# A change to a kernel

A Trainium2 kernel in raw Bass. Each change is traced through the code before it is run; then its result is given, and at the end why.

## The inputs

The reference program's inputs, by name, type and shape:

~~~text
x: float32 [64, 64, 128]
ctx_1024: float32 [64, 64, 128]
g_xattn: float32 [1]
g_ffn: float32 [1]
L0_xattn_ln1_g: float32 [128]
L0_xattn_ln1_b: float32 [128]
L0_xattn_ln2_g: float32 [128]
L0_xattn_ln2_b: float32 [128]
L0_xattn_Wq: float32 [128, 128]
L0_xattn_Wk: float32 [128, 128]
L0_xattn_Wv: float32 [128, 128]
L0_xattn_Wfc: float32 [128, 128]
L0_ffn_Wg: float32 [128, 8]
L0_ffn_Ws1: float32 [128, 256]
L0_ffn_Ws3: float32 [128, 256]
L0_ffn_Ws2: float32 [256, 128]
L0_ffn_We1: float32 [8, 128, 256]
L0_ffn_We3: float32 [8, 128, 256]
L0_ffn_We2: float32 [8, 256, 128]
~~~

## The kernel

This version passes the check below. Parts that the changes do not touch are left out, as marked.

~~~python
from contextlib import ExitStack
import concourse.bass as bass
from concourse import mybir
ALU = mybir.AluOpType
ACT = mybir.ActivationFunctionType
AX_X = mybir.AxisListType.X
F32 = mybir.dt.float32
F32R = mybir.dt.float32r
I32 = mybir.dt.int32
P = 128
EPS = 1e-5
def gated_attention_and_experts(nc, x, ctx_in, g_xattn, g_ffn, ln1_g, ln1_b, ln2_g, ln2_b,
                                wq, wk, wv, wfc, wg, ws1, ws3, ws2, we1, we3, we2, out, w_dram):
    B, L, D = x.shape
    E, _, F = we1.shape
    HEADS = 16
    HD = D // HEADS
    SCALE = float(HD) ** -0.5
    NT = B * L // P
    HG = HEADS // 4
    CG = HG * HD
    NE = E + 1
    FH = F // P
    CH = 4
    NC = NT // CH
    CT = CH * P
    UP = 2 * F
    EW = UP + FH * D
    WALL = NE * EW
    WSL = 2 * P
    SPLITS = WALL // WSL
    WS_FROM = 4
    CLEARED_FIRST = 9
    T = B * L
    ROWS = CT
    HALF = ROWS // 2
    FULLS = 12
    HALVES = 7
    DYN = FULLS + HALVES
    SLOTS = E + DYN
    JMAX = T // ROWS
    STARTS = 2 * E + 1
    HIGHEST = E - 1
    TS = T + HALF
    XROWS = E * TS + ROWS
    XW = D + 2
    NOWHERE = 1000.0
    LARGEST = 1e38
    ZROWS = 8
    YROWS = 2 * T + SLOTS * ROWS
    XALL = -(-XROWS // (P * ZROWS)) * P * ZROWS
    WBUF = 5
    OWN = 3
    XT = 3
    YBUF = 4
    RING = 6
    XBUF = 4
    SHARED = NC
    BEFORE = SHARED - 2
    LB = 4
    MVS = 4 * LB
    UNITS = SHARED + SLOTS
    GROUPS = [(0, 8), (8, 16), (16, 24), (24, 32)]
    NG = len(GROUPS)
    QW = 4 * HD
    QT = D // QW
    NHP = HEADS // 2
    assert B % 2 == 0 and L == 64 and D == P and WALL % WSL == 0 and T % ROWS == 0 and NT == 32
# ... lines 69 to 72 left out
    xs = nc.dram_tensor("expert_rows", (XALL, XW), F32).ap()
    ys = nc.dram_tensor("token_sums", (YROWS, D), F32).ap()
    with ExitStack() as stack:
        def sb(name, shape, dt=F32):
            return stack.enter_context(nc.sbuf_tensor(name, shape, dt))
        def sem(name):
            return stack.enter_context(nc.semaphore(name))
        x_sb = sb("x_sb", [P, NT, D])
        c_sb = sb("c_sb", [P, NT, XW])
# ... lines 82 to 84 left out
        xT_hi = sb("xT_hi", [P, NC, CT], F32R)
        xT_lo = sb("xT_lo", [P, NC, CT], F32R)
# ... lines 87 to 133 left out
        GT = max(z - a for a, z in GROUPS)
# ... lines 135 to 138 left out
        carry = sb("carry", [P, NG + 1, E])
        pos = sb("pos", [P, 2, NT], I32)
        ones = sb("ones", [P, P])
# ... lines 142 to 144 left out
        more_than = sb("more_than", [P, 2, E, JMAX])
# ... lines 146 to 158 left out
        key_step = sb("key_step", [P, STARTS])
        place_at = sb("place_at", [P, DYN])
        slot_e = sb("slot_e", [P, DYN])
        slot_late = sb("slot_late", [P, DYN])
        slot_at = sb("slot_at", [P, DYN])
        slot_w = sb("slot_w", [P, DYN], I32)
        slot_row = sb("slot_row", [P, DYN], I32)
# ... lines 166 to 177 left out
        got2 = xT_lo[:, :, :].bitcast(F32).rearrange("p c (k d) -> p (c k) d", d=D)
        h_hi = sb("h_hi", [P, 2 * FH, CT], F32R)
        h_lo = sb("h_lo", [P, 2 * FH, CT], F32R)
        x_spare = {low: (xT_lo if low else xT_hi)[:, XT:BEFORE, :].rearrange("p c t -> p (c t)") for low in (False, True)}
        def by_tile(v):
            return v.rearrange("p (t e) -> p t e", e=E)
        ps = stack.enter_context(nc.psum_tensor("ps", [P, 8, 512], F32))
# ... lines 185 to 197 left out
        p_totals = ps[:, 7, 2 * D + 64:2 * D + 64 + E]
# ... lines 199 to 250 left out
        g_ready = sem("g_ready")
# ... lines 252 to 254 left out
        y_ready = sem("y_ready")
# ... lines 256 to 260 left out
        counted = sem("counted")
        ranked = sem("ranked")
        pos_ready = sem("pos_ready")
        totals_ready = sem("totals_ready")
        slots_ready = sem("slots_ready")
        scattered = sem("scattered")
        wbuf_in = [sem(f"wbuf{i}_in") for i in range(WBUF)]
        xrows_in = [sem(f"xrows{i}_in") for i in range(XBUF)]
        rows_turned = sem("rows_turned")
        rows_hi = sem("rows_hi")
# ... lines 271 to 284 left out
        FIRST, LAST = -3, NT + 5
        def attention_steps(step, first):
            for t in range(FIRST, LAST + 1):
                step(t, t % 2)
                if t == NT:
                    first()
        def expert_units(unit):
            for n in range(UNITS):
                unit(n)
        def within(i):
            return not isinstance(i, int) or 0 <= i < NT
        def reused(i, n=2):
            return not isinstance(i, int) or i >= n
        def up_bank(q, which):
            return 2 * (1 - q % 2) + which
        def slot_of(n):
            return n - BEFORE if BEFORE <= n < BEFORE + SLOTS else None
        def chunk_of(n):
            return n if n < BEFORE else n - SLOTS
        def expert_of(s):
            return s if s < HIGHEST else HIGHEST if s == SLOTS - 1 else None
        def found_of(s):
            return s - HIGHEST if HIGHEST <= s < SLOTS - 1 else None
        def groups_of(s):
            d = found_of(s)
            return CH if d is not None and d < FULLS else CH // 2
        def columns(n):
            s = slot_of(n)
            return CT if s is None else groups_of(s) * P
        def pieces(n):
            return columns(n) * FH // CT
        FIRST_PIECE = [0]
        for n in range(UNITS):
            FIRST_PIECE.append(FIRST_PIECE[n] + pieces(n))
        UNIT_OF = [n for n in range(UNITS) for _ in range(pieces(n))]
        def pieces_of(n):
            return range(FIRST_PIECE[n], FIRST_PIECE[n + 1])
        def lead(n):
            return 0 if n < 0 else UNIT_OF[min(FIRST_PIECE[n + 1] + 1, len(UNIT_OF) - 1)]
        def raised_in(n):
            return range(lead(n - 1) + 1, lead(n) + 1)
        def in_piece(n, f):
            return slice(0, CT) if pieces(n) == FH else slice(f * HALF, (f + 1) * HALF)
        def piece_of(n, f):
            return FIRST_PIECE[n] + min(f, pieces(n) - 1)
        def stores(s):
            return 16 * sum(groups_of(r) for r in range(s % YBUF, s, YBUF))
        def all_stores(m, but=0):
            return 16 * sum(groups_of(r) for r in range(m, SLOTS - but, YBUF))
        def yrows(s):
            return (yrows_a if s % YBUF < 2 else yrows_b)[:, s % 2, 0:groups_of(s) * P]
        def wbuf(b, low):
            if b < OWN:
                return (wbuf_lo if low else wbuf_hi)[:, b, :]
            return x_spare[low][:, (b - OWN) * EW:(b - OWN + 1) * EW]
        def w_of(n, low):
            s = slot_of(n)
            if s is not None and found_of(s) is not None:
                return wbuf(found_of(s) % WBUF, low)
            e = E if s is None else expert_of(s)
            return (w_lo if low else w_hi)[:, e * EW:(e + 1) * EW]
        def w_up(n, low, which, f):
            at = which * F + f * P
            return w_of(n, low)[:, at:at + P]
        def w_down(n, low, f):
            at = UP + f * D
            return w_of(n, low)[:, at:at + D]
        def x_chunk(n):
            return chunk_of(n) if slot_of(n) is None else slot_of(n) % XT
        def xT_tile(t, i):
            flat = t[:, :, :].rearrange("p c t -> p (c t)")
            return flat[:, i * P:(i + 1) * P] if isinstance(i, int) else flat[:, bass.ts(i, P)]
        def splits(t):
            return range(max(2 * (t - WS_FROM), 0), min(2 * (t - WS_FROM) + 2, SPLITS))
        def w_slice(j):
            return slice(j * WSL, (j + 1) * WSL)
        GATE_STEP = [14, 22, 30, None]
        COUNT_STEP = [16, 24, 32, None]
        RANK_STEP = [17, 25, 33, None]
        TAIL_UNIT = 0
        TURN_FROM = 1
        def turned_in(n):
            if n < BEFORE - 1:
                return []
            later = [u for u in raised_in(n + 1) if slot_of(u) is not None] if n + 1 < UNITS else []
            return list(raised_in(n)) + later if n == BEFORE - 1 else later
        def scatter_tiles(t):
            if 18 <= t < NT:
                return range(t - 18, t - 17)
            return {NT: [14], NT + 1: [15], NT + 2: [16], NT + 3: [17], NT + 4: [18], NT + 5: [19]}.get(t, [])
        def x2_bank(t):
            return p_x2 if t <= NT else p_x2_turn if t == NT + 1 else p_x2_late
        IN_FROM = [0, 4, 8, 20]
        def stats_tiles(t):
            if t < 2:
                return {-2: [4, 5], -1: [6, 7], 0: [8, 9], 1: [10, 11]}.get(t, [])
            return [t + 10] if t + 10 < NT else []
        @block.sync
        def _(sp):
            for k, (i0, i1) in enumerate(zip(IN_FROM, IN_FROM[1:] + [NT])):
                sp.dma_start(c_sb[:, i0:i1, 0:D], ct[:, i0:i1, :]).then_inc(c_in[k], 16)
                sp.dma_start(x_sb[:, i0:i1, :], xt[:, i0:i1, :]).then_inc(x_in[k], 16)
                if k == 0:
                    sp.wait_ge(small_in, 16 * 7)
                    sp.wait_ge(w_in, 64)
            blocks = xs.rearrange("(n p r) d -> n p (r d)", p=P, r=ZROWS)
            def load_slice(j):
                if j >= RING:
                    sp.wait_ge(w_split, j - RING + 1)
                e, part = divmod(j, 3)
                if part < 2:
                    src = ((we1, we3)[part][e] if e < E else (ws1, ws3)[part])
                    to = w_raw[:, j % RING, :]
                else:
                    src = (we2[e] if e < E else ws2).rearrange("(h f) d -> f h d", f=P)
                    to = w_raw[:, j % RING, :].rearrange("p (h d) -> p h d", h=FH)
                sp.dma_start(to, src).then_inc(w_slice_in[j % RING], 16)
            def clear_rows(n):
                sp.dma_start(blocks[n], zeros[:, :]).then_inc(rows_zero, 16)
            for j in range(SPLITS):
                load_slice(j)
                if j == RING - 1:
                    sp.wait_ge(zeros_set, 2)
                    for n in range(CLEARED_FIRST):
                        clear_rows(n)
# ... lines 410 to 413 left out
            def load_rows(s):
                e, d = expert_of(s), found_of(s)
                at = e * TS if d is None else sp.value_load(slot_row[0:1, d:d + 1], min_val=0, max_val=XROWS - ROWS)
                if s >= XBUF:
                    sp.wait_ge(rows_lo, s - XBUF + 1)
                k = groups_of(s)
                rows = xs[at:at + k * P, :] if d is None else xs[bass.ds(at, k * P), :]
                sp.dma_start(xrows[:, s % XBUF, 0:k, :].rearrange("p k d -> p (k d)"),
                             rows.rearrange("(p r) d -> p (r d)", p=P)).then_inc(xrows_in[s % XBUF], 16)
            def load_weights(d):
                b = d % WBUF
                e = sp.value_load(slot_w[0:1, d:d + 1], min_val=0, max_val=(E - 1) * EW)
                if d >= WBUF:
                    sp.wait_ge(y_ready, BEFORE + HIGHEST + d - WBUF + 1)
                elif d >= OWN:
                    sp.wait_ge(g_ready, FIRST_PIECE[BEFORE])
                for low, of in ((False, w_hi), (True, w_lo)):
                    sp.dma_start(wbuf(b, low).bitcast(F32), of[:, bass.ds(e, EW)].bitcast(F32)).then_inc(wbuf_in[b], 16)
            sp.wait_ge(w_split, SPLITS)
            sp.wait_ge(slots_ready, 1)
            for d in range(OWN):
                load_weights(d)
            sp.wait_ge(scattered, 16 * 2 * NT)
            for s in range(XBUF + 2):
                load_rows(s)
            for d in range(OWN, WBUF):
                load_weights(d)
# ... lines 441 to 444 left out
                    load_weights(found_of(s) + WBUF)
            def load_sums(to, at, landed):
                for c in range(NC):
                    sp.dma_start(to[:, c * CH:(c + 1) * CH, :].rearrange("p t d -> p (t d)"),
                                 ys[at + c * CT:at + (c + 1) * CT, :].rearrange("(p r) d -> p (r d)", p=P)).then_inc(
                                     landed[c], 16)
            sp.wait_ge(rows_lo, SLOTS)
            for m in range(YBUF):
                sp.wait_ge(ys_stored[m], all_stores(m, 1))
            load_sums(got1, 0, got_lower)
            sp.wait_ge(y_ready, UNITS)
            for m in range(YBUF):
                sp.wait_ge(ys_stored[m], all_stores(m))
            load_sums(got2, T, got_higher)
            for c in range(NC):
                o = slice(c * CH, (c + 1) * CH)
                sp.wait_ge(result_ready, c + 1)
                sp.dma_start(ot[:, o, :], x_sb[:, o, :]).then_inc(out_done, 16)
            sp.wait_ge(out_done, 16 * NC)
        @block.gpsimd
        def _(pool):
# ... lines 466 to 476 left out
            pool.wait_ge(mask_step, 3)
            pool.tensor_tensor(head_ab[:, 0:2, :], head_ab[:, 0:2, :], head_ab[:, 2:4, :], ALU.add).then_inc(mask_step, 1)
            pool.wait_ge(mask_step, 4)
            pool.tensor_tensor(head_mask[:, :], head_ab[:, 0, :], head_ab[:, 1, :], ALU.add).then_inc(mask_ready, 1)
            pool.wait_ge(mask_ready, 1)
            pool.iota(order[:, :], [[-1, E]], base=E, channel_multiplier=0,
                      allow_small_or_imprecise_dtypes=True).then_inc(consts_ready, 1)
            pool.memset(minus_half[:, :, :], -0.5)
            pool.memset(eps[:, :, :], EPS).then_inc(scale_step, 1)
            pool.wait_ge(scale_step, 1)
            def tables(part):
# ... lines 488 to 494 left out
                if part == 1:
# ... lines 496 to 504 left out
                    pool.iota(carry[:, 0, :], [[TS // P, E]], base=0, channel_multiplier=0,
                              allow_small_or_imprecise_dtypes=True).then_inc(table_step, 1)
                if part == 2:
                    pool.wait_ge(table_step, 2)
# ... lines 509 to 527 left out
            def scatter(i):
                pool.wait_ge(pos_ready, 1 + [i < z for _, z in GROUPS].index(True))
                if i == 0:
                    pool.wait_ge(rows_zero, 16 * (XALL // (P * ZROWS)))
                for k in range(2):
                    pool.indirect_dma_start(out=xs, out_offset=bass.IndirectOffsetOnAxis(pos[:, k, i:i + 1], 0),
                                            in_=c_sb[:, i, :], in_offset=None).then_inc(scattered, 16)
            def scale_first(k, part):
                o = slice(k * LB % MVS, k * LB % MVS + LB)
                one = scale_in[:, o, 1]
                at = k * SC + 1
                if part == 0:
                    pool.wait_ge(aggr_done, (k + 1) * LB)
                    if k > 0:
                        pool.wait_ge(scale_ready, k)
                    pool.tensor_tensor(var_eps[:, :, :], mv[:, o, :, 1], eps[:, :, :], ALU.add).then_inc(scale_step, 1)
                    pool.wait_ge(scale_step, at + 1)
                    pool.tensor_tensor(one, var_eps[:, :, 1], minus_half[:, :, 1], ALU.pow).then_inc(scale_step, 1)
                if part == 1:
                    pool.wait_ge(scale_step, at + 2)
                    pool.tensor_tensor(var_x[:, :], mv[:, o, 1, 1], one, ALU.mult).then_inc(scale_step, 1)
                    pool.wait_ge(scale_step, at + 3)
                    pool.tensor_tensor(var_x[:, :], var_x[:, :], one, ALU.mult).then_inc(scale_step, 1)
                    pool.wait_ge(scale_step, at + 4)
                    pool.tensor_tensor(var_x[:, :], var_x[:, :], eps[:, :, 0], ALU.add).then_inc(scale_step, 1)
                if part == 2:
                    pool.wait_ge(scale_step, at + 5)
                    pool.tensor_tensor(rstd_b[:, :], var_x[:, :], minus_half[:, :, 0], ALU.pow).then_inc(scale_step, 1)
                    pool.wait_ge(scale_step, at + 6)
                    pool.tensor_tensor(one, rstd_b[:, :], one, ALU.mult).then_inc(scale_step, 1)
                if part == 3:
                    pool.wait_ge(scale_step, at + 7)
                    pool.tensor_tensor(scale_in[:, o, 0], var_eps[:, :, 0], minus_half[:, :, 0],
                                       ALU.pow).then_inc(scale_ready, 1)
            SC = 7
            def step(t, b):
                m = 1 - b
                i = t + 1
# ... lines 566 to 601 left out
            def scatter_sums(n):
                s = slot_of(n)
                pool.wait_ge(y_taken, n + 1)
                for k in range(groups_of(s)):
                    pool.indirect_dma_start(out=ys, out_offset=bass.IndirectOffsetOnAxis(y_at[:, s, k:k + 1], 0),
                                            in_=yrows(s)[:, k * D:(k + 1) * D], in_offset=None).then_inc(
                                                ys_stored[s % YBUF], 16)
            def unit(n):
                if n == TAIL_UNIT:
                    for i in range(20, 24):
                        scatter(i)
                if n == TAIL_UNIT + 1:
                    for i in range(24, 32):
                        scatter(i)
                if n >= TURN_FROM and slot_of(n - 1) is not None:
                    scatter_sums(n - 1)
# ... lines 618 to 622 left out
        def _(act):
# ... lines 624 to 632 left out
            def gate_exponentials(g):
                t0, t1 = GROUPS[g]
                if g > 0:
                    act.wait_ge(pos_ready, g)
                act.wait_ge(logits_ready, t1)
                act.activation(by_tile(gate_tmp[:, 0, 0:(t1 - t0) * E]), p_logit[:, t0:t1, :], ACT.Exp,
                               scale=-1.0).then_inc(gate_exp, 1)
# ... lines 640 to 701 left out
            def silu(n):
                for q in pieces_of(n):
                    act.wait_ge(g_ready, q + 1)
                    if q >= 2:
                        act.wait_ge(h_done, q - 1)
                    else:
                        act.wait_ge(o_ready, NT)
                    act.activation(act_g[:, q % 2, :], ps[:, up_bank(q, 0), :], ACT.Silu).then_inc(silu_done, 1)
            def high(n):
                for q in pieces_of(n):
                    act.wait_ge(h_done, q + 1)
                    if q >= 4:
                        act.wait_ge(y_ready, UNIT_OF[q - 4] + 1)
                    act.activation(h_hi[:, q % 4, :], h[:, q % 2, :], ACT.Copy).then_inc(h_hi_done, 1)
            def high_rows(n):
                act.wait_ge(rows_turned, slot_of(n) + 1)
                act.wait_ge(g_ready, FIRST_PIECE[(x_chunk(n) if slot_of(n) < XT else n - XT) + 1])
                w = columns(n)
                act.activation(xT_hi[:, x_chunk(n), 0:w], ps[:, 7, 0:w], ACT.Copy).then_inc(rows_hi, 1)
            def take_sums(n):
                act.wait_ge(y_ready, n + 1)
                if n >= 2:
                    act.wait_ge(y_turned, n - 1)
                w = columns(n)
                act.activation(yT[:, n % 2, 0:w], ps[:, 4 + n % 2, 0:w], ACT.Copy).then_inc(yT_ready, 1)
            def first():
                silu(0)
                high(0)
            def unit(n):
                if n == TAIL_UNIT:
                    gate_exponentials(NG - 1)
                turned, raised = turned_in(n), raised_in(n)
                if n == BEFORE - 1:
                    take_sums(n)
                for slot in turned:
                    high_rows(slot)
                for one in raised:
                    silu(one)
                for one in raised:
                    high(one)
                if n != BEFORE - 1:
                    take_sums(n)
            def scale_sums():
                for c in range(NC):
                    act.wait_ge(got_lower[c], 16)
                    if c == 0:
                        act.wait_ge(shares_ready, 1)
                    for i in range(c * CH, (c + 1) * CH):
                        last = act.activation(got1[:, i, :], got1[:, i, :], ACT.Copy, scale=top1[:, i:i + 1])
                    last.then_inc(scaled, 1)
# ... lines 752 to 755 left out
        def _(dve):
# ... lines 757 to 763 left out
            def then(instruction):
                count[0] += 1
                instruction.then_inc(route, 1)
                dve.wait_ge(route, count[0])
            def routing(g, part):
# ... lines 769 to 773 left out
                def spread(v):
                    return v.unsqueeze(2).broadcast_to(full)
                def turned(v):
                    return v[:, 0:E * m].rearrange("p (e t) -> p t e", e=E)
                def pick(scores, top, which, picked):
                    then(dve.tensor_tensor(key, scores, spread(top), ALU.is_equal))
                    then(dve.tensor_tensor(key, key, late, ALU.mult))
                    then(dve.tensor_reduce(which, key, AX_X, ALU.max))
                    then(dve.tensor_tensor(picked, key, spread(which), ALU.is_equal))
# ... lines 783 to 807 left out
            def places(g):
                t0, t1 = GROUPS[g]
                tiles, m = slice(t0, t1), t1 - t0
                both = [P, 2, m, E]
                picks = gate_tmp[:, 2:4, 0:m * E].rearrange("p k (t e) -> p k t e", e=E)
                at = gate_tmp[:, 0:2, 0:m * E].rearrange("p k (t e) -> p k t e", e=E)
                dve.wait_ge(ranked, g + 1)
                then(dve.tensor_tensor(at, p_rank[:, 0:E * m].rearrange("p (e t) -> p t e", e=E).unsqueeze(1)
                                       .broadcast_to(both), picks, ALU.mult))
                then(dve.tensor_reduce(place_of[:, :, 0:m], at, AX_X, ALU.add))
                dve.tensor_copy(pos[:, :, tiles], place_of[:, :, 0:m]).then_inc(pos_ready, 1)
            def shares(part):
                if part == 0:
                    dve.reciprocal(top1[:, :], top1[:, :])
                    then(dve.reciprocal(top2[:, :], top2[:, :]))
                    then(dve.tensor_tensor(share[:, :], top1[:, :], top2[:, :], ALU.add))
                if part == 1:
                    then(dve.reciprocal(share[:, :], share[:, :]))
                    then(dve.tensor_scalar(share[:, :], share[:, :], gate3[:, 0:1], None, ALU.mult))
                    then(dve.tensor_tensor(top1[:, :], top1[:, :], share[:, :], ALU.mult))
                if part == 2:
                    dve.tensor_tensor(lower_first[:, :], first_pick[:, :], rank[:, :], ALU.is_gt)
                    then(dve.tensor_tensor(lower_second[:, :], rank[:, :], first_pick[:, :], ALU.is_gt))
                    then(dve.tensor_tensor(top2[:, :], top2[:, :], share[:, :], ALU.mult))
                if part == 3:
                    dve.tensor_tensor(share_tmp[:, 0, :], top1[:, :], lower_first[:, :], ALU.mult)
                    dve.tensor_tensor(share_tmp[:, 1, :], top2[:, :], lower_second[:, :], ALU.mult)
                    dve.tensor_tensor(share_tmp[:, 2, :], top1[:, :], lower_second[:, :], ALU.mult)
                    then(dve.tensor_tensor(share_tmp[:, 3, :], top2[:, :], lower_first[:, :], ALU.mult))
                if part == 4:
                    dve.tensor_tensor(top1[:, :], share_tmp[:, 0, :], share_tmp[:, 1, :], ALU.add)
                    dve.tensor_tensor(top2[:, :], share_tmp[:, 2, :], share_tmp[:, 3, :], ALU.add).then_inc(shares_ready, 1)
            def slot_table():
                def over(v, shape, axis):
                    return v.unsqueeze(axis).broadcast_to(shape)
                dve.wait_ge(totals_ready, 1)
                everyone = [P, 2, E, JMAX]
                then(dve.tensor_tensor(cmp_j[:, :, :, :],
                                       p_totals.unsqueeze(1).unsqueeze(3).broadcast_to(everyone), more_than[:, :, :, :],
                                       ALU.is_gt))
                then(dve.tensor_reduce(blocks_of[:, :, :], cmp_j[:, :, :, :], AX_X, ALU.add))
                then(dve.tensor_tensor(blocks_of[:, 1, :], blocks_of[:, 1, :], blocks_of[:, 0, :], ALU.subtract))
                shape = [P, 2, E + 1, E]
                then(dve.tensor_tensor(cmp_e[:, :, :, :], earlier[:, :, :].unsqueeze(1).broadcast_to(shape),
                                       blocks_of[:, :, :].unsqueeze(2).broadcast_to(shape), ALU.mult))
                then(dve.tensor_reduce(blocks_to[:, :, :], cmp_e[:, :, :, :], AX_X, ALU.add))
                fulls = blocks_to[:, 0, E:E + 1]
                dve.tensor_scalar(start_at[:, 0:E], blocks_to[:, 0, 0:E], 2.0, None, ALU.mult)
                then(dve.scalar_tensor_tensor(out=start_at[:, E:STARTS], in0=fulls.broadcast_to([P, E + 1]), scalar=2.0,
                                              in1=blocks_to[:, 1, :], op0=ALU.mult, op1=ALU.add))
                then(dve.scalar_tensor_tensor(out=key_row[:, 1:1 + STARTS], in0=start_at[:, :], scalar=-float(HALF),
                                              in1=base_row[:, :], op0=ALU.mult, op1=ALU.add))
                odd = key_row[:, 1 + E:1 + 2 * E]
                then(dve.scalar_tensor_tensor(out=odd, in0=blocks_of[:, 0, :], scalar=float(ROWS), in1=odd,
                                              op0=ALU.mult, op1=ALU.add))
                dve.tensor_tensor(key_step[:, :], key_row[:, 1:1 + STARTS], key_row[:, 0:STARTS], ALU.subtract)
                then(dve.scalar_tensor_tensor(out=place_at[:, :], in0=before_it[:, 1, :], scalar=fulls,
                                              in1=before_it[:, 0, :], op0=ALU.min, op1=ALU.add))
                shape = [P, DYN, STARTS]
                then(dve.tensor_tensor(started[:, :, :], over(place_at[:, :], shape, 2), over(start_at[:, :], shape, 1),
                                       ALU.is_ge))
                then(dve.tensor_tensor(weighed[:, :, :], started[:, :, :], over(expert_step[:, :], shape, 1), ALU.mult))
                then(dve.tensor_reduce(slot_e[:, :], weighed[:, :, :], AX_X, ALU.add))
                then(dve.tensor_tensor(weighed[:, :, :], started[:, :, :], over(key_step[:, :], shape, 1), ALU.mult))
                then(dve.tensor_reduce(slot_at[:, :], weighed[:, :, :], AX_X, ALU.add))
                then(dve.tensor_scalar(slot_w[:, :], slot_e[:, :], float(EW), None, ALU.mult))
                then(dve.tensor_scalar(slot_late[:, :], slot_e[:, :], -1.0, float(E), ALU.mult, ALU.add))
                then(dve.scalar_tensor_tensor(out=slot_at[:, :], in0=place_at[:, :], scalar=float(HALF),
                                              in1=slot_at[:, :], op0=ALU.mult, op1=ALU.add))
                dve.tensor_scalar(slot_row[:, :], slot_at[:, :], float(E * TS), None, ALU.min).then_inc(slots_ready, 1)
            def normalise(i, b):
                if within(i):
                    dve.wait_ge(scale_ready, i // LB + 1)
                    if reused(i):
                        dve.wait_ge(norm_turned, i - 1)
                    o = i % MVS
                    dve.tensor_scalar(norm[:, b, 0, :], c_sb[:, i, 0:D], mv[:, o, 0, 0:1], scale_in[:, o, 0:1],
                                      ALU.subtract, ALU.mult)
                    dve.tensor_scalar(norm[:, b, 1, :], x_sb[:, i, :], mv[:, o, 1, 0:1], scale_in[:, o, 1:2],
                                      ALU.subtract, ALU.mult).then_inc(norm_ready, 1)
            def first_stats(tiles):
                for j, i in enumerate(tiles):
                    if i in IN_FROM:
                        dve.wait_ge(c_in[IN_FROM.index(i)], 16)
                        dve.wait_ge(x_in[IN_FROM.index(i)], 16)
                    if i >= 2:
                        dve.wait_ge(aggr_done, i - 1)
                    dve.bn_stats(stats[:, i % 2, 0, :], c_sb[:, i, 0:D])
                    dve.bn_stats(stats[:, i % 2, 1, :], x_sb[:, i, :]).then_inc(stats_done, 1)
            def first_aggregates(tiles):
                for i in tiles:
                    dve.wait_ge(stats_done, i + 1)
                    dve.bn_aggr(mv[:, i % MVS, 0, :], stats[:, i % 2, 0, :])
                    dve.bn_aggr(mv[:, i % MVS, 1, :], stats[:, i % 2, 1, :]).then_inc(aggr_done, 1)
            def step(t, b):
# ... lines 903 to 939 left out
                    dve.wait_ge(fc_ready, i + 1)
                if t in RANK_STEP:
                    places(RANK_STEP.index(t))
                if within(i):
                    if isinstance(i, int) and i == 0:
                        dve.wait_ge(gate_ready, 1)
                    dve.scalar_tensor_tensor(out=x_sb[:, i, :], in0=p_out, scalar=gate[:, 0:1], in1=x_sb[:, i, :],
                                             op0=ALU.mult, op1=ALU.add).then_inc(x2_ready, 1)
                if within(t - 3):
                    dve.wait_ge(stats2_done, t - 2)
# ... lines 950 to 965 left out
                if within(i):
                    dve.wait_ge(aggr2_done, i + 1)
                    dve.tensor_scalar(var2_eps[:, m:m + 1], mv2[:, m, 1:2], EPS, None, ALU.add).then_inc(var2_done, 1)
            def hidden(units):
                raised = [q for n in units for q in pieces_of(n)]
                for q in raised:
                    dve.wait_ge(u_ready, q + 1)
                    dve.wait_ge(silu_done, q + 1)
                    if q >= 2:
                        dve.wait_ge(low_done, q - 1)
                    dve.tensor_tensor(h[:, q % 2, :], ps[:, up_bank(q, 1), :], act_g[:, q % 2, :],
                                      ALU.mult).then_inc(h_done, 1)
                for q in raised:
                    dve.wait_ge(h_hi_done, q + 1)
                    if q >= 4:
                        dve.wait_ge(y_ready, UNIT_OF[q - 4] + 1)
                    dve.tensor_tensor(h_lo[:, q % 4, :], h[:, q % 2, :], h_hi[:, q % 4, :].bitcast(F32),
                                      ALU.subtract).then_inc(low_done, 1)
            def low_rows(n):
                s = slot_of(n)
                k, w = groups_of(s), columns(n)
                dve.wait_ge(xrows_in[s % XBUF], 16 * (s // XBUF + 1))
                if s >= 2:
                    dve.wait_ge(rows_lo, s - 1)
                dve.scalar_tensor_tensor(out=second[:, s % 2, 0:k], in0=xrows[:, s % XBUF, 0:k, D + 1],
                                         scalar=float(E - expert_of(s)) if found_of(s) is None else
                                         slot_late[:, found_of(s):found_of(s) + 1],
                                         in1=xrows[:, s % XBUF, 0:k, D], op0=ALU.not_equal,
                                         op1=ALU.add).then_inc(second_found, 1)
                dve.wait_ge(rows_hi, s + 1)
                c = x_chunk(n)
                dve.tensor_tensor(xT_lo[:, c, 0:w], ps[:, 7, 0:w], xT_hi[:, c, 0:w].bitcast(F32), ALU.subtract)
                dve.wait_ge(second_found, s + 1)
                dve.scalar_tensor_tensor(out=y_at[:, s, 0:k], in0=second[:, s % 2, 0:k], scalar=float(T),
                                         in1=nowhere[:, s, 0:k], op0=ALU.mult, op1=ALU.min).then_inc(rows_lo, 1)
            def add_sums(n):
                dve.wait_ge(y_turned, n + 1)
                s = slot_of(n)
                if s is None:
                    c = chunk_of(n)
                    to = x_sb[:, c * CH:(c + 1) * CH, :].rearrange("p t d -> p (t d)")
                    dve.scalar_tensor_tensor(out=to, in0=ps[:, 6, :], scalar=gate3[:, 0:1], in1=to, op0=ALU.mult,
                                             op1=ALU.add).then_inc(y_taken, 1)
                else:
                    if s >= YBUF:
                        dve.wait_ge(ys_stored[s % YBUF], stores(s))
                    dve.tensor_copy(yrows(s), ps[:, 6, 0:columns(n)]).then_inc(y_taken, 1)
            def unit(n):
# ... lines 1014 to 1018 left out
                    slot_table()
                if TAIL_UNIT + 2 <= n < TAIL_UNIT + 7:
                    shares(n - TAIL_UNIT - 2)
                if n == BEFORE - 1:
                    add_sums(n - 1)
                for slot in turned_in(n):
                    low_rows(slot)
                hidden(raised_in(n))
                if n >= TURN_FROM and n != BEFORE - 1:
                    add_sums(n - 1)
            def combine():
                dve.wait_ge(y_taken, UNITS)
                for c in range(NC):
                    dve.wait_ge(scaled, c + 1)
                    o = slice(c * CH, (c + 1) * CH)
                    dve.tensor_tensor(x_sb[:, o, :], x_sb[:, o, :], got1[:, o, :], ALU.add).then_inc(lower_added, 1)
                dve.wait_ge(shares_ready, 1)
                for c in range(NC):
                    dve.wait_ge(lower_added, c + 1)
                    dve.wait_ge(got_higher[c], 16)
                    for i in range(c * CH, (c + 1) * CH):
                        last = dve.scalar_tensor_tensor(out=x_sb[:, i, :], in0=got2[:, i, :], scalar=top2[:, i:i + 1],
                                                        in1=x_sb[:, i, :], op0=ALU.mult, op1=ALU.add)
                    last.then_inc(result_ready, 1)
            for i in range(0, LB, 2):
                first_stats([i, i + 1])
                first_aggregates([i, i + 1])
            attention_steps(step, lambda: hidden([0]))
            expert_units(unit)
            add_sums(UNITS - 1)
            combine()
        @block.tensor
        def _(pe):
            pe.wait_ge(consts_ready, 1)
            pe.wait_ge(w_in, 64)
            def count_before(g):
                t0, t1 = GROUPS[g]
                m = (t1 - t0) * E
                pe.wait_ge(counted, g + 1)
                pe.matmul(p_rank[:, 0:m], not_before[:, :], chosen[:, 0:m], start=True, stop=False)
                pe.matmul(p_rank[:, 0:m], ones[:, :], so_far[:, 0:m], start=False, stop=False)
                pe.matmul(p_rank[:, 0:m].rearrange("p (e t) -> p e t", e=E), ones[:, :],
                          carry[:, g, :].unsqueeze(2).broadcast_to([P, E, t1 - t0]), start=False,
                          stop=True).then_inc(ranked, 1)
            def step(t, b):
                m = 1 - b
# ... lines 1065 to 1075 left out
                def scores(part, done):
                    for g in range(2):
                        for s in range(2):
                            c = slice(CG * (2 * g + part), CG * (2 * g + part) + CG)
                            o = slice(L * s, L * s + L)
                            last = pe.matmul(ps[o, 2 + g, HG * L * part:HG * L * (part + 1)], qT[c, b, o],
                                             k_mask[c, b, s, :, :].rearrange("p h k -> p (h k)"), start=True, stop=True)
                    last.then_inc(done, 1)
# ... lines 1084 to 1096 left out
                if within(t - 3) or within(t - 6):
                    pe.wait_ge(x2_ready, min(t - 2, NT) if isinstance(t, int) else t - 2)
                i = t - 6
                if within(i):
# ... lines 1101 to 1103 left out
                    pe.matmul(p_logit[:, i, :], xT_f32[:, b, :], wg_raw[:, :], start=True,
                              stop=True).then_inc(logits_ready, 1)
                if t in RANK_STEP:
                    count_before(RANK_STEP.index(t))
                i = t + 1
                if within(i):
                    pe.wait_ge(sT_ready, i + 1)
                    if reused(i, 1):
                        pe.wait_ge(k_out, i)
                    pe.matmul(p_k, wk_sb[:, :], sT[:, m, :], start=True, stop=True).then_inc(k_ready, 1)
                i = t - 1
                if within(i):
# ... lines 1116 to 1138 left out
                if within(i):
                    pe.wait_ge(attn_ready, i + 1)
                    if within(t + 1):
                        pe.wait_ge(k_out, t + 2)
                    pe.matmul(p_out, attnT[:, b, :], wfc_sb[:, :], start=True, stop=True).then_inc(fc_ready, 1)
                i = t - 5
                if within(i):
# ... lines 1146 to 1183 left out
            def up(n):
                s = slot_of(n)
                if s is None:
                    pe.wait_ge(xT_lo_ready, (chunk_of(n) + 1) * CH)
                else:
                    pe.wait_ge(rows_lo, s + 1)
                    d = found_of(s)
                    if d is not None:
                        pe.wait_ge(wbuf_in[d % WBUF], 32 * (d // WBUF + 1))
                for q in pieces_of(n):
                    up_piece(n, q)
            def down(n):
                m = n % 2
                for f in range(FH):
                    q = piece_of(n, f)
                    pe.wait_ge(low_done, q + 1)
                    if f == 0 and n >= 2:
                        pe.wait_ge(yT_ready, n - 1)
                    o = ps[:, 4 + m, 0:columns(n)]
                    hi = h_hi[:, q % 4, in_piece(n, f)]
                    pe.matmul(o, w_down(n, False, f), hi, start=f == 0, stop=False)
                    pe.matmul(o, w_down(n, True, f), hi, start=False, stop=False)
                    last = pe.matmul(o, w_down(n, False, f), h_lo[:, q % 4, in_piece(n, f)], start=False, stop=f == FH - 1)
                last.then_inc(y_ready, 1)
            def turn_rows(n):
                s = slot_of(n)
                pe.wait_ge(xrows_in[s % XBUF], 16 * (s // XBUF + 1))
                if s > 0:
                    pe.wait_ge(rows_lo, s)
                else:
                    pe.wait_ge(slots_ready, 1)
                for k in range(groups_of(s)):
                    last = pe.transpose(ps[:, 7, k * P:(k + 1) * P], xrows[:, s % XBUF, k, 0:D], ident[:, :])
                last.then_inc(rows_turned, 1)
            def turn_sums(n):
                pe.wait_ge(yT_ready, n + 1)
                if n == 0:
                    pe.wait_ge(xT_f32_ready, NT - 3)
                else:
                    pe.wait_ge(y_taken, n)
                for k in range(columns(n) // P):
                    last = pe.transpose(ps[:, 6, k * P:(k + 1) * P], yT[:, n % 2, k * P:(k + 1) * P], ident[:, :])
                last.then_inc(y_turned, 1)
            def first():
                pe.wait_ge(xT_f32_ready, NT - 4)
                up_piece(0, 1)
            def unit(n):
                if n == TAIL_UNIT + 1:
                    pe.wait_ge(gate_exp, NG)
                    pe.wait_ge(counted, NG)
                    pe.matmul(p_totals, ones[:, :], carry[:, NG, :], start=True, stop=True).then_inc(totals_ready, 1)
                    count_before(NG - 1)
                if n == BEFORE - 1:
                    down(n)
                    turn_sums(n - 1)
                turned, raised = turned_in(n), raised_in(n)
                k = 2 if n == BEFORE - 1 else 1
                for slot in turned[:k]:
                    turn_rows(slot)
                for one in raised[:1]:
                    up(one)
                for slot in turned[k:]:
                    turn_rows(slot)
                for one in raised[1:]:
                    up(one)
                if n != BEFORE - 1:
                    down(n)
                    if n >= TURN_FROM:
                        turn_sums(n - 1)
            attention_steps(step, first)
            expert_units(unit)
            turn_sums(UNITS - 1)
_INS = ['x', 'ctx_1024', 'g_xattn', 'g_ffn', 'L0_xattn_ln1_g', 'L0_xattn_ln1_b', 'L0_xattn_ln2_g', 'L0_xattn_ln2_b',
        'L0_xattn_Wq', 'L0_xattn_Wk', 'L0_xattn_Wv', 'L0_xattn_Wfc', 'L0_ffn_Wg', 'L0_ffn_Ws1', 'L0_ffn_Ws3',
        'L0_ffn_Ws2', 'L0_ffn_We1', 'L0_ffn_We3', 'L0_ffn_We2']
_OUTS = [((64, 64, 128), 'float32')]
def kernel(**inputs):
# ... lines 1261 to 1266 left out
    for name in _INS:
        a = _np.ascontiguousarray(inputs[name])
        arrays[f"in_{name}_dram"] = a
        args.append(nc.dram_tensor(f"in_{name}_dram", a.shape, _mybir.dt.from_np(a.dtype), kind="ExternalInput").ap())
    for i, (shape, dtype) in enumerate(_OUTS):
        dt = _mybir.dt.from_np(_np.dtype(dtype))
        args.append(nc.dram_tensor(f"out_{i}_dram", shape, dt, kind="ExternalOutput").ap())
    args.append(nc.dram_tensor("routing_weights", (32, 8, 128), _mybir.dt.float32).ap())
# ... lines 1275 to 1279 left out
~~~

## The check

Each version is built for the chip and then run in the instruction-level simulator with its race detector on. The run must end, and the outputs must be finite and agree with the reference within bounds. A version can fail by a data race, a semaphore race, a deadlock, NaN or inf, wrong values, a read of memory that it has not written, or a refusal by the build. The simulator fills memory that was never written with NaN and refuses most reads of bytes that still belong to an earlier tile.

## Change 1, to the kernel above

~~~diff
--- before.py
+++ after.py
@@ -49,19 +49,23 @@
     ZROWS = 8
     YROWS = 2 * T + SLOTS * ROWS
     XALL = -(-XROWS // (P * ZROWS)) * P * ZROWS
-    WBUF = 5
+    WBUF = 4
     OWN = 3
     XT = 3
     YBUF = 4
     RING = 6
     XBUF = 4
     SHARED = NC
-    BEFORE = SHARED - 2
+    AHEAD = 5
+    EARLY = 3
     LB = 4
     MVS = 4 * LB
     UNITS = SHARED + SLOTS
     GROUPS = [(0, 8), (8, 16), (16, 24), (24, 32)]
     NG = len(GROUPS)
+    LATE_FROM = GROUPS[EARLY][0]
+    MOST = 16 * 2 * LATE_FROM
+    ALL = 16 * 2 * NT
     QW = 4 * HD
     QT = D // QW
     NHP = HEADS // 2
@@ -159,6 +163,8 @@
         key_step = sb("key_step", [P, STARTS])
         place_at = sb("place_at", [P, DYN])
         slot_e = sb("slot_e", [P, DYN])
+        few = sb("few", [P, E])
+        need = sb("need", [P, E], I32)
         slot_late = sb("slot_late", [P, DYN])
         slot_at = sb("slot_at", [P, DYN])
         slot_w = sb("slot_w", [P, DYN], I32)
@@ -178,7 +184,7 @@
         got2 = xT_lo[:, :, :].bitcast(F32).rearrange("p c (k d) -> p (c k) d", d=D)
         h_hi = sb("h_hi", [P, 2 * FH, CT], F32R)
         h_lo = sb("h_lo", [P, 2 * FH, CT], F32R)
-        x_spare = {low: (xT_lo if low else xT_hi)[:, XT:BEFORE, :].rearrange("p c t -> p (c t)") for low in (False, True)}
+        x_spare = {low: (xT_lo if low else xT_hi)[:, XT:AHEAD, :].rearrange("p c t -> p (c t)") for low in (False, True)}
         def by_tile(v):
             return v.rearrange("p (t e) -> p t e", e=E)
         ps = stack.enter_context(nc.psum_tensor("ps", [P, 8, 512], F32))
@@ -264,6 +270,8 @@
         totals_ready = sem("totals_ready")
         slots_ready = sem("slots_ready")
         scattered = sem("scattered")
+        first_totals = sem("first_totals")
+        need_ready = sem("need_ready")
         wbuf_in = [sem(f"wbuf{i}_in") for i in range(WBUF)]
         xrows_in = [sem(f"xrows{i}_in") for i in range(XBUF)]
         rows_turned = sem("rows_turned")
@@ -297,10 +305,14 @@
             return not isinstance(i, int) or i >= n
         def up_bank(q, which):
             return 2 * (1 - q % 2) + which
+        def unit_of(s):
+            return AHEAD + s
         def slot_of(n):
-            return n - BEFORE if BEFORE <= n < BEFORE + SLOTS else None
+            return n - AHEAD if AHEAD <= n < AHEAD + SLOTS else None
         def chunk_of(n):
-            return n if n < BEFORE else n - SLOTS
+            return n if n < AHEAD else n - SLOTS
+        def unit_of_chunk(c):
+            return c if c < AHEAD else c + SLOTS
         def expert_of(s):
             return s if s < HIGHEST else HIGHEST if s == SLOTS - 1 else None
         def found_of(s):
@@ -364,10 +376,7 @@
         TAIL_UNIT = 0
         TURN_FROM = 1
         def turned_in(n):
-            if n < BEFORE - 1:
-                return []
-            later = [u for u in raised_in(n + 1) if slot_of(u) is not None] if n + 1 < UNITS else []
-            return list(raised_in(n)) + later if n == BEFORE - 1 else later
+            return [u for u in raised_in(n + 1) if slot_of(u) is not None] if n + 1 < UNITS else []
         def scatter_tiles(t):
             if 18 <= t < NT:
                 return range(t - 18, t - 17)
@@ -414,6 +423,11 @@
             def load_rows(s):
                 e, d = expert_of(s), found_of(s)
                 at = e * TS if d is None else sp.value_load(slot_row[0:1, d:d + 1], min_val=0, max_val=XROWS - ROWS)
+                if d is None:
+                    landed = sp.value_load(need[0:1, e:e + 1], min_val=MOST, max_val=ALL)
+                    sp.wait_ge(scattered, landed)
+                else:
+                    sp.wait_ge(scattered, ALL)
                 if s >= XBUF:
                     sp.wait_ge(rows_lo, s - XBUF + 1)
                 k = groups_of(s)
@@ -424,17 +438,20 @@
                 b = d % WBUF
                 e = sp.value_load(slot_w[0:1, d:d + 1], min_val=0, max_val=(E - 1) * EW)
                 if d >= WBUF:
-                    sp.wait_ge(y_ready, BEFORE + HIGHEST + d - WBUF + 1)
+                    sp.wait_ge(y_ready, unit_of(HIGHEST + d - WBUF) + 1)
                 elif d >= OWN:
-                    sp.wait_ge(g_ready, FIRST_PIECE[BEFORE])
+                    sp.wait_ge(g_ready, FIRST_PIECE[AHEAD])
                 for low, of in ((False, w_hi), (True, w_lo)):
                     sp.dma_start(wbuf(b, low).bitcast(F32), of[:, bass.ds(e, EW)].bitcast(F32)).then_inc(wbuf_in[b], 16)
+            sp.wait_ge(need_ready, 1)
+            sp.wait_ge(scattered, MOST)
+            for s in range(XBUF):
+                load_rows(s)
             sp.wait_ge(w_split, SPLITS)
             sp.wait_ge(slots_ready, 1)
             for d in range(OWN):
                 load_weights(d)
-            sp.wait_ge(scattered, 16 * 2 * NT)
-            for s in range(XBUF + 2):
+            for s in range(XBUF, XBUF + 2):
                 load_rows(s)
             for d in range(OWN, WBUF):
                 load_weights(d)
@@ -445,6 +462,8 @@
                     load_weights(found_of(s) + WBUF)
             def load_sums(to, at, landed):
                 for c in range(NC):
+                    if to is got2 and c >= AHEAD:
+                        sp.wait_ge(g_ready, FIRST_PIECE[unit_of_chunk(c) + 1])
                     sp.dma_start(to[:, c * CH:(c + 1) * CH, :].rearrange("p t d -> p (t d)"),
                                  ys[at + c * CT:at + (c + 1) * CT, :].rearrange("(p r) d -> p (r d)", p=P)).then_inc(
                                      landed[c], 16)
@@ -452,7 +471,7 @@
             for m in range(YBUF):
                 sp.wait_ge(ys_stored[m], all_stores(m, 1))
             load_sums(got1, 0, got_lower)
-            sp.wait_ge(y_ready, UNITS)
+            sp.wait_ge(y_ready, unit_of(SLOTS))
             for m in range(YBUF):
                 sp.wait_ge(ys_stored[m], all_stores(m))
             load_sums(got2, T, got_higher)
@@ -529,6 +548,8 @@
                 pool.wait_ge(pos_ready, 1 + [i < z for _, z in GROUPS].index(True))
                 if i == 0:
                     pool.wait_ge(rows_zero, 16 * (XALL // (P * ZROWS)))
+                if i == LATE_FROM:
+                    pool.wait_ge(scattered, MOST)
                 for k in range(2):
                     pool.indirect_dma_start(out=xs, out_offset=bass.IndirectOffsetOnAxis(pos[:, k, i:i + 1], 0),
                                             in_=c_sb[:, i, :], in_offset=None).then_inc(scattered, 16)
@@ -731,16 +752,13 @@
                 if n == TAIL_UNIT:
                     gate_exponentials(NG - 1)
                 turned, raised = turned_in(n), raised_in(n)
-                if n == BEFORE - 1:
-                    take_sums(n)
                 for slot in turned:
                     high_rows(slot)
                 for one in raised:
                     silu(one)
                 for one in raised:
                     high(one)
-                if n != BEFORE - 1:
-                    take_sums(n)
+                take_sums(n)
             def scale_sums():
                 for c in range(NC):
                     act.wait_ge(got_lower[c], 16)
@@ -875,6 +893,11 @@
                 then(dve.scalar_tensor_tensor(out=slot_at[:, :], in0=place_at[:, :], scalar=float(HALF),
                                               in1=slot_at[:, :], op0=ALU.mult, op1=ALU.add))
                 dve.tensor_scalar(slot_row[:, :], slot_at[:, :], float(E * TS), None, ALU.min).then_inc(slots_ready, 1)
+            def needs():
+                dve.wait_ge(first_totals, 1)
+                then(dve.tensor_tensor(few[:, :], p_totals, more_than[:, 1, :, 0], ALU.is_lt))
+                dve.tensor_scalar(need[:, :], few[:, :], float(ALL - MOST), float(MOST), ALU.mult,
+                                  ALU.add).then_inc(need_ready, 1)
             def normalise(i, b):
                 if within(i):
                     dve.wait_ge(scale_ready, i // LB + 1)
@@ -940,6 +963,8 @@
                     dve.wait_ge(fc_ready, i + 1)
                 if t in RANK_STEP:
                     places(RANK_STEP.index(t))
+                if t == RANK_STEP[EARLY - 1]:
+                    needs()
                 if within(i):
                     if isinstance(i, int) and i == 0:
                         dve.wait_ge(gate_ready, 1)
@@ -966,7 +991,7 @@
                 if within(i):
                     dve.wait_ge(aggr2_done, i + 1)
                     dve.tensor_scalar(var2_eps[:, m:m + 1], mv2[:, m, 1:2], EPS, None, ALU.add).then_inc(var2_done, 1)
-            def hidden(units):
+            def hidden(units, between):
                 raised = [q for n in units for q in pieces_of(n)]
                 for q in raised:
                     dve.wait_ge(u_ready, q + 1)
@@ -975,6 +1000,7 @@
                         dve.wait_ge(low_done, q - 1)
                     dve.tensor_tensor(h[:, q % 2, :], ps[:, up_bank(q, 1), :], act_g[:, q % 2, :],
                                       ALU.mult).then_inc(h_done, 1)
+                between()
                 for q in raised:
                     dve.wait_ge(h_hi_done, q + 1)
                     if q >= 4:
@@ -1019,13 +1045,12 @@
                     slot_table()
                 if TAIL_UNIT + 2 <= n < TAIL_UNIT + 7:
                     shares(n - TAIL_UNIT - 2)
-                if n == BEFORE - 1:
-                    add_sums(n - 1)
                 for slot in turned_in(n):
                     low_rows(slot)
-                hidden(raised_in(n))
-                if n >= TURN_FROM and n != BEFORE - 1:
-                    add_sums(n - 1)
+                def sums():
+                    if n >= TURN_FROM:
+                        add_sums(n - 1)
+                hidden(raised_in(n), sums)
             def combine():
                 dve.wait_ge(y_taken, UNITS)
                 for c in range(NC):
@@ -1043,7 +1068,7 @@
             for i in range(0, LB, 2):
                 first_stats([i, i + 1])
                 first_aggregates([i, i + 1])
-            attention_steps(step, lambda: hidden([0]))
+            attention_steps(step, lambda: hidden([0], lambda: None))
             expert_units(unit)
             add_sums(UNITS - 1)
             combine()
@@ -1104,6 +1129,9 @@
                     pe.matmul(p_logit[:, i, :], xT_f32[:, b, :], wg_raw[:, :], start=True,
                               stop=True).then_inc(logits_ready, 1)
                 if t in RANK_STEP:
+                    if t == RANK_STEP[EARLY - 1]:
+                        pe.wait_ge(counted, EARLY)
+                        pe.matmul(p_totals, ones[:, :], carry[:, EARLY, :], start=True, stop=True).then_inc(first_totals, 1)
                     count_before(RANK_STEP.index(t))
                 i = t + 1
                 if within(i):
@@ -1233,23 +1261,18 @@
                     pe.wait_ge(counted, NG)
                     pe.matmul(p_totals, ones[:, :], carry[:, NG, :], start=True, stop=True).then_inc(totals_ready, 1)
                     count_before(NG - 1)
-                if n == BEFORE - 1:
-                    down(n)
-                    turn_sums(n - 1)
                 turned, raised = turned_in(n), raised_in(n)
-                k = 2 if n == BEFORE - 1 else 1
-                for slot in turned[:k]:
+                for slot in turned[:1]:
                     turn_rows(slot)
                 for one in raised[:1]:
                     up(one)
-                for slot in turned[k:]:
+                for slot in turned[1:]:
                     turn_rows(slot)
                 for one in raised[1:]:
                     up(one)
-                if n != BEFORE - 1:
-                    down(n)
-                    if n >= TURN_FROM:
-                        turn_sums(n - 1)
+                if n >= TURN_FROM:
+                    turn_sums(n - 1)
+                down(n)
             attention_steps(step, first)
             expert_units(unit)
             turn_sums(UNITS - 1)
~~~

### Trace

1. Hunks in order.
 - Constants: WBUF 5→4, BEFORE=6 becomes AHEAD=5, plus EARLY=3, LATE_FROM=24, MOST=16·2·24=768, ALL=1024.
 - New tiles `few`, `need`; `x_spare` covers chunks 3:5; new semaphores `first_totals`, `need_ready`; unit/chunk helpers; `turned_in` without its special case.
 - SP: `load_rows` waits on `scattered` by a loaded value; slots 0..3 load before the `w_split` wait; `load_weights` indices; `got2` loads wait on `g_ready` for chunks ≥5 and on `y_ready` 32.
 - Pool: tile 24 waits `scattered` ≥ 768.
 - ACT: one order for `take_sums`. DVE: `needs()`, and `add_sums` moves between the halves of `hidden`. PE: early `p_totals` matmul in bank 7, and `turn_sums(n-1)` before `down(n)`.

2. Sizes. SPLITS is loaded as `divmod(j, 3)`, and F=256, E=8 fits: FH=2, EW=768, 27 slices. SLOTS=27, UNITS=35. Spare is 2·512=1024 columns; only b=3 uses it, at 0:768. It fits. Units 32..34 are chunks 5..7, outside the spare.

3. Pieces. Units 0..4 have 2, slots 0..6 (units 5..11) 1, units 12..23 2, units 24..31 1, units 32..34 2. FIRST_PIECE[5]=10, [12]=17, [24]=41, [32]=49, [33]=51. Hence raised_in(3)=[4], raised_in(4)=[5,6], raised_in(10)=[12], raised_in(11)=[], raised_in(23)=[24,25], raised_in(30)=[32], raised_in(31)=[]. So turned_in(3)=[5,6], turned_in(4)=[7], turned_in(22)=[24,25], and each slot is turned one unit before it is raised.

4. Deadlock in unit 3? PE: turn slot 0, up(4), turn slot 1, turn_sums(2), down(3). DVE does low_rows(0), low_rows(1), then hidden([4]). Pieces 8, 9 reuse the banks of 6, 7, whose products DVE made in unit 2, so up(4) need not await this unit's DVE work (the wait itself is in `up_piece`, left out). Slot 1 then needs `rows_lo` 1, from low_rows(0). Unit 4: up(5) needs `rows_lo` 1 and up(6) 2, both from unit 3. Unit 22 has the same form as unit 3.

5. Reordered sums. `turn_sums(n-1)` needs `yT_ready` n (ACT's end of unit n-1, fed by down(n-1)) and `y_taken` n-1 (DVE unit n-1). DVE's `add_sums(n-1)` then needs `y_turned` n, which PE reaches after its ups and without this unit's low halves. `down(n)` needs `low_done` for pieces of n, raised no later than unit n-1. ACT's `high` for q≥4 asks `y_ready` of UNIT_OF[q-4]: in unit 10, q=18 gives piece 14, unit 9; in unit 30, q=50 gives 46, unit 29. Both downs precede on PE. No cycle.

6. Removed block at BEFORE-1: it held down, turn_sums, take_sums and add_sums, all still present once per unit with their own waits. Bank 6 is guarded by `pe.wait_ge(y_taken, n)`, banks 4/5 by `yT_ready` n-1, and yT by `y_turned` n-1.

7. SP order. All slices and clears are issued before `need_ready` (lines 410 to 413 are left out, but precede it). `need_ready` comes from DVE at t=33, `scattered` 768 from pool tiles 0..23, none needing later SP work. Slot 4's load needs `rows_lo` 1, slot 5's `rows_lo` 2: both from DVE unit 3. load_weights(3) needs `g_ready` 10: unit 4's pieces, raised in unit 3. Later, load_weights(d) waits for slot 7+d-4. Before slot s's down, PE needs `up` at most to about slot s+2, whose weights were issued when slot s-2 finished. The loop header at 441 to 444 is left out. Nothing blocks.

8. Can value 768 be met by other increments? Pool's `if i == LATE_FROM: pool.wait_ge(scattered, MOST)` precedes any increment beyond 48 DMAs. Full multiples, as the Trainium skill's DMA page demands. 1024 is the total. Closed.

9. Does 768 suffice for slot e? It reads rows e·TS to e·TS+255. `carry[:, 0]` is 34·e per partition, so the ones-matmul gives e·4352 plus the count over tiles 0..23. Since `blocks_of[:, 1]` minus `blocks_of[:, 0]` yields the half blocks, index 1 is the lower threshold; at j=0 it should be e·TS+256, though its table is left out. Fewer gives `need`=256+768=1024, otherwise 768. Ranks follow tile order through `carry` and `so_far`, so the first 256 rows come from early tiles. Values agree.

10. Late scatters write xs while SP reads it. Are these a race by whole-tensor extent? Late ranks lie past those 256 rows, so bytes are disjoint. The passing code already reads `ys` rows below T with the last slot's indirect stores unfinished (`all_stores(m, 1)`), so actual rows count.

11. Early `p_totals` matmul, bank 7. `pe.wait_ge(counted, EARLY)` is the wait that `count_before(2)` makes next, so the new write starts no earlier than counted 3, as that one would. start=True clears bits, but the groups on PE follow one another, and `p_totals` data stays. DVE reads after `first_totals`, within `then(...)`. PE's next totals write waits `counted` NG, raised after later DVE routing. If p_x2_late were in bank 7, PE at t=34 first waits `x2_ready` 32, raised by DVE after `needs()`. Ordered as far as printed.

12. `needs` operands: one PSUM tensor and one SBUF tensor, legal; an I32 output as `slot_w` has. The read of `few` follows `then`'s wait; SP's value_load follows `need_ready`. `more_than` comes from pool `tables`, left out; `slot_table` has no wait for it inside, and any wait just before it is also left out. By t=33 DVE has passed many `scale_ready` waits on pool. This stays a small doubt.

13. Weight buffer 3 and row chunks: slot 0's `high_rows` asks `g_ready` 2, slot 2's 6, slot 3 (unit 8) FIRST_PIECE[6]=11. xT_lo follows `rows_hi`. `load_weights(3)` covers chunks 3, 4 through `g_ready` 10. Whether g_ready trails u's matmuls lies in `up_piece`, left out; the unchanged `high_rows` overwrites xT on that same signal.

14. `got2` overlays xT_lo. `y_ready` 32 ends every slot and buffer 3, so chunks 0..4 are free. Chunk 5 waits for FIRST_PIECE[33]=51, chunk 6 for 53, chunk 7 for 55. `ys_stored` still waits for all stores. Closed on step 13's reading of `g_ready`.

15. `xrows` loads now start before `slots_ready`. Its declaration is left out; a view onto attention buffers would matter, but 768 already needs pool past all its steps. Register use on SP grows by eight loads; no printed limit.

16. Weighing: no printed line yields a fault. The riskiest new access is the row load at 768 against late scatters, closed by the pool wait at LATE_FROM and the `few` threshold. Residual doubt is the table's readiness and a register wait value. Forecast: the version should pass.

Verdict before the run: it passes the check (chance of passing: 77 in 100).

### Result

The version passed the check. It also gave the right result on a Trainium2 chip.

## Why change 1 passed

A near version failed with a semaphore race:

~~~text
SemaphoreRace: SP (I-158) waits for semaphore $178 scattered1 >= 16, which can be met by Pool (I-1581) (incremented it to 16) and also by Pool (I-1630) (incremented it to 240): on hardware the wait may pass after either.
~~~

From that version to this one:

~~~diff
--- before.py
+++ after.py
@@ -65,5 +65,6 @@
     NG = len(GROUPS)
     LATE_FROM = GROUPS[EARLY][0]
-    LATE_DONE = 16 * 2 * (NT - LATE_FROM)
+    MOST = 16 * 2 * LATE_FROM
+    ALL = 16 * 2 * NT
     QW = 4 * HD
     QT = D // QW
@@ -269,5 +270,5 @@
         totals_ready = sem("totals_ready")
         slots_ready = sem("slots_ready")
-        scattered = [sem(f"scattered{k}") for k in range(2)]
+        scattered = sem("scattered")
         first_totals = sem("first_totals")
         need_ready = sem("need_ready")
@@ -424,8 +425,8 @@
                 at = e * TS if d is None else sp.value_load(slot_row[0:1, d:d + 1], min_val=0, max_val=XROWS - ROWS)
                 if d is None:
-                    tiles = sp.value_load(need[0:1, e:e + 1], min_val=16, max_val=LATE_DONE)
-                    sp.wait_ge(scattered[1], tiles)
+                    landed = sp.value_load(need[0:1, e:e + 1], min_val=MOST, max_val=ALL)
+                    sp.wait_ge(scattered, landed)
                 else:
-                    sp.wait_ge(scattered[1], LATE_DONE)
+                    sp.wait_ge(scattered, ALL)
                 if s >= XBUF:
                     sp.wait_ge(rows_lo, s - XBUF + 1)
@@ -444,5 +445,5 @@
                     sp.dma_start(wbuf(b, low).bitcast(F32), of[:, bass.ds(e, EW)].bitcast(F32)).then_inc(wbuf_in[b], 16)
             sp.wait_ge(need_ready, 1)
-            sp.wait_ge(scattered[0], 16 * 2 * LATE_FROM)
+            sp.wait_ge(scattered, MOST)
             for s in range(XBUF):
                 load_rows(s)
@@ -548,7 +549,9 @@
                 if i == 0:
                     pool.wait_ge(rows_zero, 16 * (XALL // (P * ZROWS)))
+                if i == LATE_FROM:
+                    pool.wait_ge(scattered, MOST)
                 for k in range(2):
                     pool.indirect_dma_start(out=xs, out_offset=bass.IndirectOffsetOnAxis(pos[:, k, i:i + 1], 0),
-                                            in_=c_sb[:, i, :], in_offset=None).then_inc(scattered[int(i >= LATE_FROM)], 16)
+                                            in_=c_sb[:, i, :], in_offset=None).then_inc(scattered, 16)
             def scale_first(k, part):
                 o = slice(k * LB % MVS, k * LB % MVS + LB)
@@ -894,5 +897,5 @@
                 dve.wait_ge(first_totals, 1)
                 then(dve.tensor_tensor(few[:, :], p_totals, more_than[:, 1, :, 0], ALU.is_lt))
-                dve.tensor_scalar(need[:, :], few[:, :], LATE_DONE - 16.0, 16.0, ALU.mult,
+                dve.tensor_scalar(need[:, :], few[:, :], float(ALL - MOST), float(MOST), ALU.mult,
                                   ALU.add).then_inc(need_ready, 1)
             def normalise(i, b):
~~~

The riskiest place is the early row load: an expert's rows can be fetched when only tiles 0 to 23 have been scattered, under `sp.wait_ge(scattered, landed)` with `landed` 768 or 1024. A threshold on a DMA semaphore proves something only if no other set of increments can reach it. Here 768 is all 2·24 early DMAs at 16 each, and `if i == LATE_FROM: pool.wait_ge(scattered, MOST)` keeps every later scatter from being issued before those 48 have landed. 1024 is the total of all 64. So each value can be met in one way only. Experts with fewer than the threshold rows take 1024 through `few`; for the rest, later tiles' rows lie past those fetched.

The near version had a second semaphore, `scattered[1]`, for tiles 24 to 31 and, for an expert with enough early rows, waited for 16 of the 256 it receives. The message names that wait, `scattered1 >= 16`, and two Pool increments, I-1581 and I-1630, either of which can meet it: no wait separates the sixteen late DMAs, so they can be in flight together and 16 identifies none. The differing lines remove that partial wait. The rule comes from the message and from the DMA page: several in-flight DMAs on one semaphore make an intermediate count say nothing about which bytes landed.

The trace in hindsight. The forecast was right. Step 8 decided it, with the pool wait at `LATE_FROM`; step 9 supplied the row threshold. Step 10 argues from what the passing code already does, and its fact holds: `load_sums(got1, 0, got_lower)` waits only for `all_stores(m, 1)`, which leaves out the last slot's stores. Step 3: "slots 0..6 (units 5..11) 1" recounts as right (E=8, HIGHEST=7), and FIRST_PIECE[24]=41 and [33]=51 hold. Steps 7, 11, 12, 13 and 15 lean on left-out lines; the result settles for the simulator and this chip run that the table readiness, the register waits and the early `xrows` loads gave no fault.

To carry over. When a change lets a load start on a partial count of a shared DMA semaphore, check that every increment beyond that count is ordered after the load's wait or after the increments which that wait counts.
